# A change to a kernel

A Trainium2 kernel in raw Bass. Each change is traced through the code before it is run; then its result is given, and at the end why.

## The kernel

This version passes the check below. Parts that the changes do not touch are left out, as marked.

~~~python
from contextlib import ExitStack
import concourse.bass as bass
from concourse import mybir
F32 = mybir.dt.float32
BF16 = mybir.dt.bfloat16
F16 = mybir.dt.float16
F32R = mybir.dt.float32r
I32 = mybir.dt.int32
ACT = mybir.ActivationFunctionType
ALU = mybir.AluOpType
AX = mybir.AxisListType
ds = bass.ds
P = 128
D = 64
B, S = 64, 256
TOKENS = B * S
TILES = TOKENS // P
TPB = S // P
BIG = 1e30
def bc(ap, axis, n):
    shape = list(ap.shape)
    shape.insert(axis, n)
    return ap.unsqueeze(axis).broadcast_to(shape)
# ... lines 24 to 26 left out
def chain(eng, sem, i=0, per=0, base=0):
    n = [0]
    def link(ins):
        n[0] += 1
        ins.then_inc(sem, 1)
        eng.wait_ge(sem, base + i * per + n[0])
    link.count = n
    return link
class Stage:
# ... lines 36 to 41 left out
    def sb(self, name, shape, dt=F32):
        return self.ctx.enter_context(self.nc.sbuf_tensor(f"{self.name}_{name}", shape, dt))
    def ps(self, name, shape, dt=F32):
        return self.ctx.enter_context(self.nc.psum_tensor(f"{self.name}_{name}", shape, dt))
    def sem(self, name):
        s = self.nc.alloc_semaphore(f"{self.name}_{name}")
        self.sems.append(s)
        return s
# ... lines 50 to 55 left out
def constants(nc, g):
    with Stage(nc, "const") as st:
        made = st.sem("made")
        with nc.Block() as block:
            @block.gpsimd
            def _(pool):
# ... lines 62 to 65 left out
                nc.gpsimd.affine_select(out=g.ident[:], in_=g.ident[:], compare_op=ALU.not_equal, fill=1.0,
                                        base=0, pattern=[[-1, P]], channel_multiplier=1).then_inc(made, 1)
                pool.wait_ge(made, 4)
                nc.gpsimd.tensor_copy(g.identb[:], g.ident[:]).then_inc(made, 1)
                nc.gpsimd.iota(g.lane[:], pattern=[[0, 1]], base=0, channel_multiplier=1,
                               allow_small_or_imprecise_dtypes=True).then_inc(made, 1)
                pool.wait_ge(made, 6)
def embed(nc, g, ids, tables, W, b):
# ... lines 74 to 77 left out
    NG = len(groups)
# ... lines 79 to 85 left out
    with Stage(nc, "embed") as st:
# ... lines 87 to 97 left out
        parts = st.sb("parts", [P, NG, 3, D], BF16)
# ... lines 99 to 101 left out
        hot = st.sb("hot", [P, 2, NG, 512], BF16)
        bias = st.sb("bias", [P, D])
# ... lines 104 to 115 left out
        with nc.Block() as block:
# ... lines 117 to 125 left out
            def _(pool):
# ... lines 127 to 135 left out
                for n, grp in enumerate(groups):
                    for m in range(2):
                        half = sel[:, n, 64 * m:64 * m + 64]
                        k = grp[m] if len(grp) == 2 else grp[0]
                        then(nc.gpsimd.affine_select(out=half, in_=half, compare_op=ALU.is_equal, fill=0.0, base=-k,
                                                     pattern=[[0, 64]], channel_multiplier=1))
# ... lines 142 to 156 left out
            def _(v):
# ... lines 158 to 202 left out
                for i in range(NI):
# ... lines 204 to 207 left out
                    for k, s in enumerate((slice(0, WHOLE), slice(WHOLE, NG))):
                        v.wait_ge(spread_moved, 2 * i + k + 1)
                        vec.tensor_scalar(hot[:, i % 2, s, :], spread[:, i % 2, s, :], lane_in[:, k:k + 1], None,
                                          ALU.is_equal).then_inc(hot_full, 1)
# ... lines 212 to 257 left out
def entry_norms(nc, g, gamma, beta, edges, to):
    HT, QT, BUFS = 16, 32, 4
# ... lines 260 to 265 left out
    with Stage(nc, "entry") as st:
        mean, var, std, rstd, shift, gap = (st.sb(n, [P, 2, TILES]) for n in ("mean", "var", "std", "rstd", "shift", "gap"))
        gam, bet = st.sb("gamma", [P, D]), st.sb("beta", [P, D])
        pt = [st.ps(f"pt{k}", [P, HT // 2 * P]) for k in range(BUFS)]
# ... lines 270 to 274 left out
        def wait_normed(eng, n):
            if n in THEN_ACT:
                eng.wait_ge(normed_a, THEN_ACT.index(n) + 1)
            else:
                eng.wait_ge(normed_v, THEN_DVE.index(n) + 1)
        def quarter(q):
            return slice(q * QT, (q + 1) * QT)
        def place(n):
            return g.XT[:, n * (HT // 2) * P:(n + 1) * (HT // 2) * P]
        with nc.Block() as block:
# ... lines 285 to 294 left out
            def _(v):
                vec = nc.vector
                link = chain(v, own)
                def moments(k, s):
                    m, x, d = mean[:, k, s], var[:, k, s], gap[:, k, s]
                    even, odd = g.stats[:, s, 1], g.stats[:, s, 4]
# ... lines 301 to 320 left out
                def scales_then(q):
                    v.wait_ge(std_then, q + 1)
                    scales(1, quarter(q)).then_inc(scaled_then, 1)
# ... lines 324 to 327 left out
                for n in range(NG):
# ... lines 329 to 333 left out
                    if n % 2:
                        moments(1, quarter(n // 2)).then_inc(var_then, 1)
                    if n in (4, 6, 7):
                        scales_then((4, 6, 7).index(n))
                def out(n):
                    v.wait_ge(turned, n + 1)
                    vec.tensor_copy(place(n), pt[n % BUFS][:]).then_inc(out_v, 1)
# ... lines 341 to 350 left out
            def _(act):
                def root(k, s, done):
                    nc.scalar.activation(std[:, k, s], var[:, k, s], ACT.Sqrt, bias=g.eps[:], scale=1.0 / D).then_inc(done, 1)
# ... lines 354 to 364 left out
                def out(n):
                    act.wait_ge(turned, n + 1)
                    nc.scalar.copy(place(n), pt[n % BUFS][:]).then_inc(out_a, 1)
# ... lines 368 to 390 left out
            def _(pe):
                for n in range(NG):
# ... lines 393 to 398 left out
                    t.then_inc(turned, 1)
def closing_norm(nc, g, name, x, gamma, stored):
    HT, N2 = 16, D // 2
    BY_DVE, BY_ACT, BY_POOL = (0, 3, 7), (1, 4, 6), (2, 5)
    with Stage(nc, name) as st:
# ... lines 404 to 410 left out
        with nc.Block() as block:
# ... lines 412 to 416 left out
            def _(v):
# ... lines 418 to 427 left out
                even, odd = g.stats[:, :, 1], g.stats[:, :, 4]
# ... lines 429 to 445 left out
            def _(act):
                act.wait_ge(var_ready, 1)
                nc.scalar.activation(std[:], var[:], ACT.Sqrt, bias=g.eps[:], scale=1.0 / D).then_inc(std_ready, 1)
# ... lines 449 to 466 left out
def turned_norm(nc, g, name, src, keep=None, doubled=False, constant=False, known=False, again=None):
    HT = 16
    N2 = D // 2
    BUFS = 4
    if known:
        QT, BY_ACT, BY_POOL, BY_DVE = TILES, (1, 5), (3, 7), (0, 2, 4, 6)
        ORDER, OUT_DVE = (0, 3, 2, 1, 4, 7, 6, 5), (4, 7, 6)
    else:
        QT, BY_ACT, BY_POOL, BY_DVE = 2 * HT, (0, 2), (1, 3, 4), (5, 6, 7)
        ORDER, OUT_DVE = (0, 1, 2, 3, 4, 5, 6, 7), (5, 6)
    QUARTERS = TILES // QT
    OUT_ACT = tuple(n for n in ORDER if n not in OUT_DVE)
    ones = doubled or constant
    with Stage(nc, name) as st:
# ... lines 481 to 486 left out
        pt = [st.ps(f"pt{k}", [P, HT // 2 * P]) for k in range(BUFS)]
        params, own, ones_made, pool_own = (st.sem(n) for n in ("params", "vec_own", "ones_made", "pool_own"))
        var_ready, std_ready, scaled = st.sem("var_ready"), st.sem("std_ready"), st.sem("scaled")
        normed_a, normed_v, normed_p, turned, out_a, out_v, doubled_in = (
            st.sem(n) for n in ("normed_a", "normed_v", "normed_p", "turned", "out_a", "out_v", "doubled_in"))
# ... lines 492 to 498 left out
        def room_free(eng, n, mine):
            at = mine.index(n)
            if keep is None and at >= 2:
                eng.wait_ge(turned, ORDER.index(mine[at - 2]) + 1)
        def scale_known(eng, n):
            eng.wait_ge(scaled, n * HT // QT + 1)
        def out(eng, n, op, done):
            eng.wait_ge(turned, ORDER.index(n) + 1)
# ... lines 507 to 514 left out
        with nc.Block() as block:
            @block.sync
            def _(sp):
# ... lines 518 to 521 left out
                if doubled:
                    for n in ORDER:
# ... lines 524 to 528 left out
                        sp.dma_start(g.XT[D:P, s], g.XT[0:D, s]).then_inc(doubled_in, 16)
# ... lines 530 to 543 left out
            def _(v):
                vec = nc.vector
                link = chain(v, own)
                def gather(q, part):
                    for t in range(q * QT + part * HT, q * QT + (part + 1) * HT):
                        m = vec.bn_stats(stats[:, t, :], src[:, t, :])
                    return m
                def moments(q):
                    s = slice(q * QT, (q + 1) * QT)
                    even, odd = stats[:, s, 1], stats[:, s, 4]
                    vec.tensor_tensor(mean[:, s], even, odd, ALU.add)
                    vec.tensor_tensor(var[:, s], stats[:, s, 2], stats[:, s, 5], ALU.add)
                    link(vec.tensor_tensor(gap[:, s], even, odd, ALU.subtract))
# ... lines 557 to 564 left out
                    link(vec.reciprocal(rstd[:, s], gap[:, s]))
# ... lines 566 to 568 left out
                def scales(q):
                    s = slice(q * QT, (q + 1) * QT)
                    v.wait_ge(std_ready, q + 1)
                    link(vec.reciprocal(rstd[:, s], std[:, s]))
# ... lines 573 to 592 left out
                else:
                    for q in range(QUARTERS):
# ... lines 595 to 609 left out
            def _(act):
                def root(q):
                    s = slice(q * QT, (q + 1) * QT)
                    act.wait_ge(var_ready, q + 1)
                    if again is None:
                        nc.scalar.activation(std[:, s], var[:, s], ACT.Sqrt, bias=g.eps[:], scale=1.0 / D).then_inc(std_ready, 1)
                    else:
                        nc.scalar.activation(std[:, s], var[:, s], ACT.Sqrt).then_inc(std_ready, 1)
                def norm(n):
# ... lines 619 to 621 left out
                    for t in range(HT):
                        a = n * HT + t
                        m = nc.scalar.activation(to[:, t, first:], src[:, a, first:], ACT.Identity, bias=shift[:, a:a + 1],
                                                 scale=rstd[:, a:a + 1])
                    m.then_inc(normed_a, 1)
                def plain(to, x):
                    if again is not None:
                        return nc.scalar.activation(to, x, ACT.Identity, bias=gb[:, 1:2], scale=gb[:, 0:1])
                    return nc.scalar.copy(to, x)
# ... lines 631 to 650 left out
            def _(pe):
                if ones:
                    pe.wait_ge(ones_made, 1)
                for at, n in enumerate(ORDER):
                    for done, mine in ((normed_a, BY_ACT), (normed_p, BY_POOL), (normed_v, BY_DVE)):
                        if n in mine:
                            pe.wait_ge(done, mine.index(n) + 1)
                    if at >= BUFS:
                        free = ORDER[at - BUFS]
                        if free in OUT_ACT:
                            pe.wait_ge(out_a, OUT_ACT.index(free) + 1)
                        else:
                            pe.wait_ge(out_v, OUT_DVE.index(free) + 1)
                    for m in range(HT // 2):
                        t = nc.tensor.transpose(pt[at % BUFS][:, m * P:(m + 1) * P],
                                                place(n)[:, 2 * m:2 * m + 2, :].rearrange("p m d -> p (m d)"), g.ident[:])
                    t.then_inc(turned, 1)
def top2_steps(nc, v, link, st, L, G, E, hot, tmp):
    n, N = L.shape[0], L.shape[1]
    rev = st.sb("rev", [n, E])
    v1, v2, r, w1, w2 = (st.sb(x, [n, N]) for x in ("v1", "v2", "r", "w1", "w2"))
    made = st.sem("rev_made")
    diff_ready, exp_ready = st.sem("top2_diff"), st.sem("top2_exp")
    def pool_part(pool):
        nc.gpsimd.iota(rev[:], pattern=[[-1, E]], base=E, channel_multiplier=0,
                       allow_small_or_imprecise_dtypes=True).then_inc(made, 1)
    def act_part(act):
        act.wait_ge(diff_ready, 1)
        nc.scalar.activation(w2[:], v2[:], ACT.Exp).then_inc(exp_ready, 1)
    def one_hot(best):
        link(nc.vector.tensor_reduce(best[:], L, AX.X, ALU.max))
        link(nc.vector.tensor_tensor(hot, L, bc(best[:], 2, E), ALU.is_equal))
        link(nc.vector.tensor_tensor(tmp, hot, bc(rev[:], 1, N), ALU.mult))
        link(nc.vector.tensor_reduce(r[:], tmp, AX.X, ALU.max))
        link(nc.vector.tensor_tensor(hot, bc(rev[:], 1, N), bc(r[:], 2, E), ALU.is_equal))
    def vector_part():
        v.wait_ge(made, 1)
        one_hot(v1)
        link(nc.vector.tensor_copy(G, hot))
        link(nc.vector.scalar_tensor_tensor(L, hot, -3e38, L, ALU.mult, ALU.add))
        one_hot(v2)
        nc.vector.tensor_tensor(v2[:], v2[:], v1[:], ALU.subtract).then_inc(diff_ready, 1)
        v.wait_ge(exp_ready, 1)
        link(nc.vector.tensor_scalar(w1[:], w2[:], 1.0, None, ALU.add))
        link(nc.vector.reciprocal(w1[:], w1[:]))
        link(nc.vector.tensor_tensor(w2[:], w2[:], w1[:], ALU.mult))
        link(nc.vector.tensor_tensor(G, G, bc(w1[:], 2, E), ALU.mult))
        link(nc.vector.tensor_tensor(hot, hot, bc(w2[:], 2, E), ALU.mult))
# ... lines 699 to 718 stand in the diff
                sp.dma_start(w[D:P, :], Wr).then_inc(loaded, 16)
                sp.dma_start(bias[:], br.partition_broadcast(P)).then_inc(loaded, 16)
                ahead.sync(sp)
            @block.tensor
            def _(pe):
                pe.wait_ge(loaded, 48)
# ... lines 725 to 756 stand in the diff
AHEAD_OF_UNITS = 8
class GateSplit:
    def __init__(self, nc, g, st, E, scratch, tiles=TILES):
        self.nc, self.g, self.E, self.tiles = nc, g, E, tiles
        self.g3 = g.GT[:, TOKENS // 2:].rearrange("p (t c) -> p t c", c=D)[:, 0:tiles]
        self.rest = scratch[:, 0:tiles]
        self.pt = [st.ps(f"gt{k}", [P, 8 * P], BF16) for k in range(2)]
        self.split, self.turned, self.moved, self.zeroed = (
# ... lines 765 to 779 stand in the diff
            if c >= 2:
                pe.wait_ge(self.moved, c - 1)
            for m in range(min(8, self.tiles // 2 - 8 * c)):
                pair = self.g3[:, 16 * c + 2 * m:16 * c + 2 * m + 2, :].rearrange("p t c -> p (t c)")
                t = self.nc.tensor.transpose(self.pt[c % 2][:, m * P:(m + 1) * P], pair, self.g.identb[:])
            t.then_inc(self.turned, 1)
    def scalar(self, act):
        for c in range(-(-self.tiles // 16)):
            act.wait_ge(self.turned, c + 1)
            n = min(8, self.tiles // 2 - 8 * c) * P
            self.nc.scalar.copy(self.g.GT[:, c * 8 * P:c * 8 * P + n], self.pt[c % 2][:, 0:n]).then_inc(self.moved, 1)
class ExpertTables:
    def __init__(self, nc, st, W1, W2, b1=None, b2=None, Wg=None):
        E, _, F = W1.shape
        self.nc, self.E, self.F, self.gated = nc, E, F, Wg is not None
        self.sources = W1, W2, b1, b2, Wg
        self.w1 = st.sb("w", [P, E, F])
        self.wg = st.sb("wg", [P, E, F]) if self.gated else None
        self.w2 = st.sb("w2", [F, E, D])
        self.b1s, self.b2f = (None, None) if self.gated else (st.sb("b1", [F, E]), st.sb("b2f", [P, D]))
        self.pick = st.sb("pick", [P, E, P], BF16)
        self.loaded, self.cleared, self.picked = st.sem("loaded"), st.sem("cleared"), st.sem("picked")
        self.LOADS = 5 if self.gated else 10
    def sync(self, sp):
        W1, W2, b1, b2, Wg = self.sources
        E, halves, loaded = self.E, (slice(0, D), slice(D, P)), self.loaded
        for half in halves:
            sp.dma_start(self.w1[half], W1.rearrange("e d f -> d e f")).then_inc(loaded, 16)
        if self.gated:
            for half in halves:
                sp.dma_start(self.wg[half], Wg.rearrange("e d f -> d e f")).then_inc(loaded, 16)
        sp.dma_start(self.w2[:], W2.rearrange("e f d -> f e d")).then_inc(loaded, 16)
        if not self.gated:
            with self.nc.allow_non_contiguous_dma(reason="small bias, turned"):
                sp.dma_start(self.b1s[:], b1.rearrange("e f -> f e")).then_inc(loaded, 16)
            sp.wait_ge(self.cleared, 2)
            for base in (0, D):
                for n in range(3):
                    sp.dma_start(self.b2f[base + n * E:base + (n + 1) * E, :], b2).then_inc(loaded, 16)
    def gpsimd(self, pool):
        pick = self.pick
        self.nc.gpsimd.memset(pick[:].rearrange("p e q -> p (e q)").bitcast(F32), 0.0).then_inc(self.cleared, 1)
        if not self.gated:
            self.nc.gpsimd.memset(self.b2f[:], 0.0).then_inc(self.cleared, 1)
        pool.wait_ge(self.cleared, 1 if self.gated else 2)
        done = 0
        for base in (0, D):
            for n in range(3):
                self.nc.gpsimd.affine_select(out=pick[:], in_=pick[:], compare_op=ALU.not_equal, fill=1.0, base=-base - n * self.E,
                                             pattern=[[-1, self.E], [0, P]], channel_multiplier=1).then_inc(self.picked, 1)
                done += 1
                pool.wait_ge(self.picked, done)
class ExpertSort:
    def __init__(self, nc, g, st, W1, W2, W3):
        self.nc, self.g = nc, g
        self.sources = W1, W2, W3
        self.E = E = W1.shape[0]
# ... lines 837 to 849 left out
        rest = self.g.XT[:, TOKENS // 2:TOKENS // 2 + (2 * SORTED - TILES) * D].rearrange("p (t c d) -> p t c d", c=2, d=D)
        self.back = [whole[:, 8 * k:8 * k + 8] if 16 * k < TILES else rest[:, 8 * k - TILES // 2:8 * k + 8 - TILES // 2]
# ... lines 852 to 858 left out
        for half in (slice(0, D), slice(D, P)):
# ... lines 860 to 880 left out
        vec, t = self.nc.vector, slice(8 * k, 8 * k + 8)
# ... lines 882 to 887 left out
def route_sorted(nc, g, name, Wr, br, sort, ahead):
    E, COUNT, DENSE = sort.E, sort.COUNT, TILES - SORTED
    with Stage(nc, name) as st:
        lg, gt = st.sb("L", [P, TILES, E]), st.sb("G", [P, DENSE, E])
        L, G = lg[:], gt[:]
        w, bias, rev = (st.sb(n, [P, E]) for n in ("w", "bias", "rev"))
        PAIRS = TILES // 2
        parts_n = max(1, PAIRS * E // 512)
        step = PAIRS // parts_n
        banks = st.ps("logits", [P, 2, 3 * 512])[:]
        pl = banks.rearrange("p k n -> p (k n)")[:, 0:TILES * E].rearrange("p (k m e) -> p k m e", k=2, e=E)
        ranks = banks[:, :, 0:SORTED * E].rearrange("p k (t e) -> p k t e", e=E)
        best, r, total, mx = (st.sb(x, [P, TILES]) for x in ("best", "r", "total", "mx"))
        both, below, all_ones = st.sb("both", [P, SORTED, E], BF16), st.sb("below", [P, P], BF16), st.sb("all_ones", [P, P], BF16)
        count, end, base = (st.sb(n, [P, E]) for n in ("count", "end", "base"))
        count_i = st.sb("count_i", [P, E], I32)
        number, expert = st.sb("number", [P, COUNT]), st.sb("expert", [P, COUNT])
        room = g.XT[:, TOKENS // 2:]
        n = SORTED * E
        hots = room[:, 0:2 * n].rearrange("p (c t e) -> p c t e", c=2, e=E)
        hot, tmp = (room[:, 2 * n + k * TILES * E:2 * n + (k + 1) * TILES * E].rearrange("p (t e) -> p t e", e=E) for k in range(2))
        at = 2 * n + 2 * TILES * E
# ... lines 910 to 914 left out
        place = lg[:].rearrange("p t e -> p (t e)")[:, COUNT * E:COUNT * E + 2 * SORTED].rearrange("p (c t) -> p c t", c=2)
        reach = lg[:].rearrange("p t e -> p (t e)")[:, 0:COUNT * E].rearrange("p (j e) -> p j e", e=E)
        loaded, own, part_full, shifted, exped, made = (
            st.sem(x) for x in ("loaded", "vec_own", "part_full", "shifted", "exped", "made"))
        both_ready, ranked = st.sem("both_ready"), st.sem("ranked")
        gates = GateSplit(nc, g, st, E, tmp, DENSE)
        with nc.Block() as block:
            @block.sync
            def _(sp):
                sp.dma_start(w[0:D, :], Wr).then_inc(loaded, 16)
                sp.dma_start(w[D:P, :], Wr).then_inc(loaded, 16)
                sp.dma_start(bias[:], br.partition_broadcast(P)).then_inc(loaded, 16)
# ... lines 927 to 929 left out
            def _(pe):
                pe.wait_ge(loaded, 48)
                for m in range(PAIRS):
                    for odd in range(2):
                        half = slice(D * odd, D * odd + D)
                        mm = nc.tensor.matmul(pl[:, odd, m, :], g.XT[half, m * P:(m + 1) * P], w[half, :], start=True, stop=True)
                    if (m + 1) % step == 0:
                        mm.then_inc(part_full, 1)
# ... lines 938 to 940 left out
                for k, m in ((1, all_ones), (0, below)):
                    for at in range(0, SORTED, per):
                        part = slice(at, min(at + per, SORTED))
                        mm = nc.tensor.matmul(ranks[:, k, part, :], m[:], both[:, part, :], start=True, stop=True)
                    mm.then_inc(ranked, 1)
                gates.tensor(pe)
            @block.vector
            def _(v):
# ... lines 949 to 951 left out
                pairs = L.rearrange("p (m two) e -> p two m e", two=2)
                for n in range(parts_n):
                    v.wait_ge(part_full, n + 1)
                    c = slice(n * step, (n + 1) * step)
                    for odd in range(2):
                        link(vec.tensor_tensor(pairs[:, odd, c, :], pl[:, odd, c, :], bc(bias[:], 1, step), ALU.add))
                link(vec.tensor_reduce(mx[:], L, AX.X, ALU.max))
                vec.tensor_tensor(L, L, bc(mx[:], 2, E), ALU.subtract).then_inc(shifted, 1)
# ... lines 960 to 1012 left out
            def _(pool):
                nc.gpsimd.iota(rev[:], pattern=[[-1, E]], base=E, channel_multiplier=0,
                               allow_small_or_imprecise_dtypes=True).then_inc(made, 1)
                nc.gpsimd.iota(number[:], pattern=[[1, COUNT]], base=0, channel_multiplier=0,
                               allow_small_or_imprecise_dtypes=True).then_inc(made, 1)
# ... lines 1018 to 1020 left out
                nc.gpsimd.affine_select(out=below[:], in_=below[:], compare_op=ALU.is_ge, fill=0.0, base=-1,
                                        pattern=[[1, P]], channel_multiplier=-1).then_inc(made, 1)
# ... lines 1023 to 1026 left out
            def _(act):
                act.wait_ge(shifted, 1)
                nc.scalar.activation(L, L, ACT.Exp).then_inc(exped, 1)
                gates.scalar(act)
def sorted_experts(nc, g, name, sort):
# ... lines 1032 to 1035 left out
    with Stage(nc, name) as st:
# ... lines 1037 to 1042 left out
        pt, yt = st.ps("pt", [P, 512]), st.ps("yt", [P, 512])
# ... lines 1044 to 1052 left out
        with nc.Block() as block:
# ... lines 1054 to 1077 left out
            def _(pe):
                def turn(j):
                    pe.wait_ge(loaded[j % NX], 16 * (j // NX + 1))
                    if j:
                        pe.wait_ge(x_moved, j)
                    nc.tensor.matmul(pt[:, 0:P], xs[:, j % NX].rearrange("p a d -> p (a d)"), g.ident[:], start=True, stop=True).then_inc(x_turned, 1)
# ... lines 1084 to 1117 left out
            def _(act):
                def move_y(j):
# ... lines 1120 to 1122 left out
                    nc.scalar.copy(yT[:, j % 2, :], yp[j % 2][:, 0:P]).then_inc(y_moved, 1)
# ... lines 1124 to 1132 left out
            def _(v):
                vec = nc.vector
                def move_x(j):
# ... lines 1136 to 1138 left out
                    vec.tensor_copy(xT[:, j % 2, :], pt[:, 0:P]).then_inc(x_moved, 1)
# ... lines 1140 to 1156 left out
def experts(nc, g, name, tables, target=None, hide=0, measure=False, first_block=0, blocks=None, spread=None, collect=None, result=None):
    E, F, gated = tables.E, tables.F, tables.gated
    U = 512
    NB = TOKENS // (2 * U) if blocks is None else blocks
    NU = NB * E
    SLOTS = 1 if gated else 2
    w1, wg, w2, b1s, b2f, pick, LOADS = (tables.w1, tables.wg, tables.w2, tables.b1s, tables.b2f, tables.pick, tables.LOADS)
    loaded, picked = tables.loaded, tables.picked
    halves = [slice(0, D), slice(D, P)]
    with Stage(nc, name) as st:
        if not gated:
            rest = st.sb("b2rest", [P, D])
# ... lines 1169 to 1181 left out
        with nc.Block() as block:
# ... lines 1183 to 1209 left out
            def _(pe):
# ... lines 1211 to 1219 left out
                def first(u):
                    if u >= SLOTS:
                        pe.wait_ge(act_done, u - SLOTS + 1)
                    hidden(u, w1, hp[u % SLOTS]).then_inc(hp_full, 1)
# ... lines 1224 to 1273 left out
            def _(act):
                act.wait_ge(loaded, 16 * LOADS)
                def move_y(i):
# ... lines 1277 to 1279 left out
                    nc.scalar.copy(yT[:], yp[:]).then_inc(y_moved, 1)
# ... lines 1281 to 1343 left out
def allocate(nc, ctx):
    g = Shared()
    def sb(name, shape, dt=F32):
        return ctx.enter_context(nc.sbuf_tensor(name, shape, dt))
    g.H = sb("H", [P, TILES, D])
    g.X = sb("X", [P, TILES, D])
    g.part_room = nc.alloc_sbuf_tensor_at("part_room", [P, TOKENS // 4], F32R, offset=nc.sbuf_base - TOKENS * D * 4 // P)
    g.XT = sb("XT", [P, TOKENS])
    g.GT = sb("GT", [P, TOKENS], BF16)
    g.hot_room = nc.alloc_sbuf_tensor_at("hot_room", [P, 5 * 1024], F32R, offset=nc.sbuf_base - 2 * TOKENS + 12 * 1024)
    g.ident, g.ones = sb("ident", [P, P]), sb("ones", [P, P])
    g.identb = sb("identb", [P, P], BF16)
# ... lines 1356 to 1358 left out
def attn0(nc, g, I, pairs):
# ... lines 1360 to 1362 left out
    with Stage(nc, "attx") as kept:
        xs = kept.sb("xs", [P, TILES, W])
        entry_norms(nc, g, I["L0_tok_gamma"], I["L0_tok_beta"], I["L2_ffn_edge_index"], xs[:, :, 0:D])
        with Stage(nc, "atta") as st:
# ... lines 1367 to 1375 left out
            pt, op = st.ps("pt", [P, TPB, S]), st.ps("op", [P, 512])
# ... lines 1377 to 1383 left out
            with nc.Block() as block:
# ... lines 1385 to 1396 left out
                def _(pe):
# ... lines 1398 to 1419 left out
                    def turn(b):
                        pe.wait_ge(prob_ready, b + 1)
                        if b:
                            pe.wait_ge(probT_ready, b)
                        for j in range(TPB):
                            for q in range(TPB):
                                m = nc.tensor.transpose(pt[:, j, q * P:(q + 1) * P], prob[:, b % 2, q, j * P:(j + 1) * P], g.ident[:])
                        m.then_inc(turned, 1)
                    def weigh(b):
                        pe.wait_ge(probT_ready, b + 1)
                        if b:
                            pe.wait_ge(o_added, b)
                        for q in range(TPB):
                            for j in range(TPB):
                                m = nc.tensor.matmul(sums[:, q, :], probT[:, b % 2, j, q * P:(q + 1) * P], xs[:, b * TPB + j, :],
                                                     start=j == 0, stop=j == TPB - 1)
                        m.then_inc(o_full, 1)
# ... lines 1437 to 1446 left out
                def _(act):
                    def exps(b):
                        act.wait_ge(max_ready, b + 1)
                        if b >= 2:
                            act.wait_ge(turned, b - 1)
                        for q in range(TPB):
                            m = nc.scalar.activation(prob[:, b % 2, q, :].rearrange("p (a k) -> p a k", a=TPB), score_region(b)[:, :, q, :],
                                                     ACT.Exp, bias=nm[:, b % 2, q:q + 1], scale=scale)
                        m.then_inc(prob_ready, 1)
# ... lines 1456 to 1501 left out
def attn2(nc, g, q, I):
# ... lines 1503 to 1505 left out
    NB = 4
# ... lines 1507 to 1542 left out
        next_shift, next_wrap, later, following, has, end, row, node = (ends_room[:, n] for n in range(8))
# ... lines 1544 to 1658 left out
                def weigh(b, hp):
                    pe.wait_ge(probT_ready, 4 * b + hp + 1)
                    if hp == 0 and b:
                        pe.wait_ge(o_moved, b)
                    for j in range(TPB):
                        for n, half in enumerate(halves):
                            m = nc.tensor.matmul(op[half, 0:S], xB[:, b % NB, j, (2 * hp + n) * D:(2 * hp + n + 1) * D],
                                                 probT[:, hp % 2, n, j, :], start=hp + j == 0, stop=hp == HP - 1 and j == 1)
                    m.then_inc(pv_done, 1)
# ... lines 1668 to 1713 left out
                def exps(b, hp):
                    act.wait_ge(max_ready, 4 * b + hp + 1)
                    if 4 * b + hp >= 2:
                        act.wait_ge(totaled, 4 * b + hp - 1)
                    for n in range(2):
                        for a in range(TPB):
                            m = nc.scalar.activation(prob[:, hp % 2, n, a, :], sc[(0, 1, 1, 0)[hp]][:, n, a * S:(a + 1) * S], ACT.Exp,
                                                     bias=nm[:, b % 2, n, hp, a:a + 1])
                    m.then_inc(summed, 1)
# ... lines 1723 to 1864 left out
def attn1(nc, g, I):
    turned_norm(nc, g, "ln_attb", g.H, constant=True)
    HEADS, DH, NEIGHBOURS = 8, 8, 31
    SORT_ROUNDS = HIDDEN["attb"] // SORT_A_ROUND
    SETS, GROUPS, ROWS = 2, 4, 32
    NB = 4
# ... lines 1871 to 1875 left out
    with Stage(nc, "attb") as st:
        w, first_row, bias = st.sb("w", [P, 3 * D]), st.sb("first_row", [P, 3 * D]), st.sb("bias", [P, 3 * D])
# ... lines 1878 to 1903 left out
        LOADS = 16 * 5 + 16 * HEADS
# ... lines 1905 to 1998 left out
                def weigh(b):
                    for u in range(2):
                        for s in range(SETS):
                            for c, lane in enumerate(lanes):
                                at = (GROUPS * s + c) * ROWS - DH * s
                                m = nc.tensor.matmul(o_p[lane, u, :], vz[:, b % NB, u, at:at + ROWS], prob[:, c, u, s, :],
                                                     start=s == 0, stop=s == SETS - 1)
                    m.then_inc(o_full, 1)
# ... lines 2007 to 2031 left out
                def exps(b):
                    act.wait_ge(st_full, b + 1)
                    if b:
                        act.wait_ge(o_full, b)
                    nc.scalar.activation(g.X[:, 0:TILES // 4, :].rearrange("p t d -> p (t d)"), r2[:].rearrange("p c n -> p (c n)"), ACT.Exp,
                                         scale=scale).then_inc(prob_ready, 1)
# ... lines 2038 to 2132 left out
def attn3(nc, g, I):
    turned_norm(nc, g, "ln_attd", g.H, known=True)
    HEADS, DH = 8, 8
    SETS, GROUPS, ROWS = 2, 4, 32
    NB = 4
    halves = [slice(0, D), slice(D, P)]
    lanes = [slice(ROWS * c, ROWS * c + ROWS) for c in range(GROUPS)]
    with Stage(nc, "attd") as st:
        w = st.sb("w", [P, 3 * D])
        both = st.sb("both", [P, 3 * D])
# ... lines 2143 to 2168 left out
        LOADS = 16 * 4 + 16 * HEADS
# ... lines 2170 to 2233 left out
                def weigh(b):
                    pe.wait_ge(decayed, b + 1)
                    pe.wait_ge(qd_ready, b + 1)
                    if b:
                        pe.wait_ge(o_moved, b)
                    for a in range(TPB):
                        for s in range(SETS):
                            for c, lane in enumerate(lanes):
                                nc.tensor.matmul(o_p[lane, a, :], head_values(b, a, s, c), prob[:, b % 2, c, a, s * P:(s + 1) * P],
                                                 start=s == 0, stop=a == 0 and s == SETS - 1)
                    for s in range(SETS):
                        for lane in lanes:
                            m = nc.tensor.matmul(o_p[lane, 1, :], state[lane, b % 2, s, :], qd[lane, b % NB, s, :],
                                                 start=False, stop=s == SETS - 1)
                    m.then_inc(o_full, 1)
# ... lines 2249 to 2361 left out
        self.E = E = W1.shape[0]
# ... lines 2363 to 2367 left out
        E = self.E
# ... lines 2369 to 2378 left out
def sequence_experts(nc, g, name, pairs, Wr, br, b1, b2, target, hide, beta):
    E = pairs.E
    NB, NH = 6, 3
# ... lines 2382 to 2385 left out
        w, bias = st.sb("w", [P, E]), st.sb("bias", [B, E])
        b1s, b2s = st.sb("b1", [E, P]), st.sb("b2", [E, 2, D])
        rev = st.sb("rev", [B, E])
# ... lines 2389 to 2391 left out
        rw, load, tmp = (st.sb(n, [B, 1, E]) for n in ("rw", "load", "tmp"))
# ... lines 2393 to 2608 left out
        self.plus, self.minus, self.turn = st.sb("plus", [P, 8]), st.sb("minus", [P, 8]), st.sb("turn", [P, 6])
# ... lines 2610 to 2641 left out
        self.at = {"vector": 0, "sync": 0}
# ... lines 2643 to 2657 left out
        vec = self.nc.vector
        link = chain(v, self.signs_own)
# ... lines 2660 to 2668 left out
        vec, n = self.nc.vector, self.at["vector"]
# ... lines 2670 to 2785 left out
class Gat:
    def __init__(self, nc, g, ctx):
        def sb(name, shape, dt=F32):
            return ctx.enter_context(nc.sbuf_tensor("gat_" + name, shape, dt))
# ... lines 2790 to 2797 left out
        at = D * CH
# ... lines 2799 to 2825 left out
    def logits(self, nc, ctx):
        def sb(name, shape):
            return ctx.enter_context(nc.sbuf_tensor("gat_" + name, shape, F32))
        self.a_dst = sb("a_dst", [P, TILES, HEADS2])
        flat = self.late_room
        self.moments, self.rstd = flat[:, 0:2 * TILES].rearrange("p (t s) -> p t s", s=2), flat[:, 2 * TILES:3 * TILES]
# ... lines 2832 to 2863 left out
        parts = st.sb("parts", [P, 2])
        count, hot, tri = st.sb("count", [P, P]), st.sb("hot", [P, 2, P]), st.sb("tri", [P, P])
        iota = st.sb("iota", [P, P])
        tot, ones = st.sb("tot", [P, TILES]), st.sb("ones", [P, TILES])
        count_p, sums_p = st.ps("count_p", [P, P]), st.ps("sums_p", [P, 2, TILES])
        made, own, floats, sampled, hot_ready, counted, copied, summed = (
            st.sem(n) for n in ("made", "vec_own", "floats", "sampled", "hot_ready", "counted", "copied", "summed"))
# ... lines 2871 to 2954 left out
GROUPS, WIDEST = len(GROUP_SIZES), max(GROUP_SIZES)
# ... lines 2956 to 2959 left out
BLOCKS = 4
# ... lines 2961 to 2971 left out
        self.turned = room[:, 2].bitcast(F16)[:, 0:len(self.blocks) * P]
        self.pt = st.ps("places", [P, 2 * 512])
        self.table = q.t_place
        self.split, self.placed, self.places_turned, self.places_moved, self.places_out = (
            st.sem(n) for n in ("split", "placed", "places_turned", "places_moved", "places_out"))
        self.OUT = 32
    def vector(self, v):
        vec = self.nc.vector
        whole = self.whole.bitcast(I32)
        vec.tensor_scalar(whole.rearrange("p (n c) -> p n c", c=ON_PE), self.src, LOW_BITS, None,
                          ALU.logical_shift_right).then_inc(self.split, 1)
        v.wait_ge(self.split, 1)
        vec.tensor_copy(self.place, whole).then_inc(self.placed, 1)
    def tensor(self, pe):
        pe.wait_ge(self.placed, 1)
        for n, (at, width) in enumerate(self.blocks):
            m = self.nc.tensor.transpose(self.pt[0:width, n * P:(n + 1) * P], self.place[:, at:at + width], self.g.ident[:])
        m.then_inc(self.places_turned, 1)
    def scalar(self, act):
        act.wait_ge(self.places_turned, 1)
        full, (_, width) = len(self.blocks) - 1, self.blocks[-1]
        for a, b, rows in ((0, 512, P), (512, full * P, P), (full * P, (full + 1) * P, width)):
            if b > a:
                m = self.nc.scalar.copy(self.turned[0:rows, a:b], self.pt[0:rows, a:b])
        m.then_inc(self.places_moved, 1)
    def sync(self, sp):
        full, (at, width) = len(self.blocks) - 1, self.blocks[-1]
# ... lines 2999 to 3002 left out
def node_logits(nc, g, q):
    with Stage(nc, "nodes") as st:
        PARTS, PAIRS = 4, TILES // 2
# ... lines 3006 to 3071 left out
    def __init__(self, st, parts, C, decay=None, reset=None):
# ... lines 3073 to 3087 left out
    def sums(self, v, link, out, before, keep, values, weights=None):
# ... lines 3089 to 3106 left out
def edge_softmax(nc, g, q, att_src):
    C, W = CHUNK, CHUNK + 1
    NI = CHUNKS // 2
    PARTS, BANKS, LANE_SLOTS = 2, WIDEST, GROUPS // 2
# ... lines 3111 to 3126 left out
        at = HEADS2 * W + C + CH
# ... lines 3128 to 3131 left out
        hot = g.hot_room[:].rearrange("p (s b t e) -> p s b t e", s=2, b=BLOCKS, t=WIDEST)
        parts = g.part_room[:].rearrange("p (s b u c) -> p s b u c", s=PARTS, b=BLOCKS, c=CH)
# ... lines 3134 to 3136 left out
        at = TOKENS // 2 + 2 * WIDEST * WIDE
# ... lines 3138 to 3146 left out
        (split, numbered, powers, att_in, hot_ready, bank_full, fetched_in, halved, selected, pe_passed, act_passed, dve_passed, bits_ready) = (
            st.sem(n) for n in ("split", "numbered", "powers", "att_in", "hot_ready", "bank_full", "fetched_in", "halved", "selected",
                                "pe_passed", "act_passed", "dve_passed", "bits_ready"))
        first_in, firsts_out = (st.sem(n) for n in ("first_in", "firsts_out"))
        cleared, own, idx_ready, rows_used, passed, diff_ready, exped, sums_ready, state_ready, starts_used = (
            st.sem(n) for n in ("cleared", "vec_own", "idx_ready", "rows_used", "pool_passed", "diff_ready", "exped",
                                "sums_ready", "state_ready", "starts_used"))
# ... lines 3154 to 3260 left out
                def exps(c):
                    act.wait_ge(diff_ready, c + 1)
                    nc.scalar.activation(weights, diff[:, 0], ACT.Exp)
                    nc.scalar.activation(inp_s[:, 0, :, 1:], diff[:, 0], ACT.Exp).then_inc(exped, 1)
                    nc.scalar.activation(decay[:, :, 1:], diff[:, 1], ACT.Exp).then_inc(exped, 1)
# ... lines 3266 to 3342 left out
                def logits(c, k, i):
                    link = chain(v, own, c, PER, 0)
                    now = q.keep[:, ds(c * C, C)]
                    vec.tensor_scalar(reset[:, :, 1:], bc(now, 1, HEADS2), -1.0, BIG, ALU.add, ALU.mult)
                    link(vec.tensor_copy(keep, now))
                    v.wait_ge(starts_in[k], 16 * i + 16)
                    for h in range(HEADS2):
                        m = vec.tensor_tensor_scan(a_dst[:, k, h, :], keep, starts[:, k, :, h], a_dst[:, 1 - k, h, C - 1:C],
                                                   ALU.mult, ALU.add)
                    m.then_inc(starts_used, 1)
                    v.wait_ge(starts_used, c + 1)
                    v.wait_ge(selected, (c + 1) * GROUPS + 2)
                    values = rows[:, k, BY_DMA:, 0:CH]
                    link(vec.tensor_tensor(prod, values.rearrange("p t (h e) -> p t h e", h=HEADS2),
                                           bc(att_p.rearrange("p (h e) -> p h e", h=HEADS2), 1, ON_PE), ALU.mult))
                    link(vec.reduce_sum(rows[:, k, BY_DMA:, CH:TAB], prod, AX.X))
                    assert link.count[0] == FIRST
# ... lines 3360 to 3462 left out
        loaded, moved, own, diff_ready, exped, done, first_in, weighed, merged_ready, stored = (
            st.sem(n) for n in ("loaded", "moved", "vec_own", "diff_ready", "exped", "done", "first_in",
                                "weighed", "merged_ready", "stored"))
# ... lines 3466 to 3533 left out
def merged_experts(nc, g, q, b_gat, gamma, beta, tables):
    E, F, U = tables.E, tables.F, 512
    GROUPS, GT = 4, TILES // 4
    NB = TOKENS // (2 * U)
    NU, PER = NB * E, NB * E // 4
    w1, w2, b1s, b2f, pick = tables.w1, tables.w2, tables.b1s, tables.b2f, tables.pick
# ... lines 3540 to 3548 left out
        at = 2 * TILES * HEADS2
# ... lines 3550 to 3552 left out
        L, G, hot, tmp = (spare[:, at + k * TILES * E:at + (k + 1) * TILES * E].rearrange("p (t e) -> p t e", e=E) for k in range(4))
# ... lines 3554 to 3557 left out
        rev = spare[:, at + 3 * CH:at + 3 * CH + E]
        rest = st.sb("b2rest", [P, D])
# ... lines 3560 to 3564 left out
        g3 = g.GT[:, TOKENS // 2:].rearrange("p (t c) -> p t c", c=D)
        own, loaded, rev_made, diff_ready, exped, var_ready, logged, std_ready, gap_ready, gap_exped = (
            st.sem(n) for n in ("vec_own", "params_in", "rev_made", "diff_ready", "exped", "var_ready", "logged", "std_ready",
                                "gap_ready", "gap_exped"))
# ... lines 3569 to 3746 left out
                def one_hot(best, s):
                    link(vec.tensor_reduce(best[:, s], L[:, s], AX.X, ALU.max))
                    link(vec.tensor_tensor(hot[:, s], L[:, s], bc(best[:, s], 2, E), ALU.is_equal))
                    link(vec.tensor_tensor(tmp[:, s], hot[:, s], bc(rev, 1, GT), ALU.mult))
                    link(vec.tensor_reduce(r[:, s], tmp[:, s], AX.X, ALU.max))
                    link(vec.tensor_tensor(hot[:, s], bc(rev, 1, GT), bc(r[:, s], 2, E), ALU.is_equal))
# ... lines 3753 to 3905 left out
~~~

## The check

Each version is built for the chip and then run in the instruction-level simulator with its race detector on. The run must end, and the outputs must be finite and agree with the reference within bounds. A version can fail by a data race, a semaphore race, a deadlock, NaN or inf, wrong values, a read of memory that it has not written, or a refusal by the build. The simulator fills memory that was never written with NaN and refuses most reads of bytes that still belong to an earlier tile.

## Change 1, to the kernel above

~~~diff
--- before.py
+++ after.py
@@ -699,20 +699,22 @@
         link(nc.vector.tensor_tensor(G, G, hot, ALU.add))
     return vector_part, pool_part, act_part
 def route(nc, g, name, Wr, br, E, ahead):
+    QUARTERS = 4
+    PAIRS, QT = TILES // 2, TILES // QUARTERS
+    QP = QT // 2
     with Stage(nc, name) as st:
         lg, gt = st.sb("L", [P, TILES, E]), st.sb("G", [P, TILES, E])
-        L, G = lg[:], gt[:]
-        w = st.sb("w", [P, E])
-        bias = st.sb("bias", [P, E])
-        PAIRS = TILES // 2
-        parts_n = max(1, PAIRS * E // 512)
-        step = PAIRS // parts_n
-        pl = st.ps("logits", [P, 2, PAIRS, E])
+        w, bias, rev = (st.sb(n, [P, E]) for n in ("w", "bias", "rev"))
+        v1, v2, r, w1, w2 = (st.sb(x, [P, TILES]) for x in ("v1", "v2", "r", "w1", "w2"))
+        pl = st.ps("logits", [P, QUARTERS, 2, 512 // 2])
         loaded, own, part_full = st.sem("loaded"), st.sem("vec_own"), st.sem("part_full")
-        hot, tmp = g.X[:, :, 0:E], g.X[:, :, E:2 * E]
-        gates = GateSplit(nc, g, st, E, tmp)
+        made, diff_ready, exp_ready = st.sem("rev_made"), st.sem("top2_diff"), st.sem("top2_exp")
+        gates = GateSplit(nc, g, st, E, g.X[:, :, E:2 * E])
+        def quarter(q):
+            return slice(q * QT, (q + 1) * QT)
+        def logits(q, odd):
+            return pl[:, q, odd, 0:QP * E].rearrange("p (m e) -> p m e", e=E)
         with nc.Block() as block:
-            parts = {}
             @block.sync
             def _(sp):
                 sp.dma_start(w[0:D, :], Wr).then_inc(loaded, 16)
@@ -725,32 +727,73 @@
                 for m in range(PAIRS):
                     for odd in range(2):
                         half = slice(D * odd, D * odd + D)
-                        mm = nc.tensor.matmul(pl[:, odd, m, :], g.XT[half, m * P:(m + 1) * P], w[half, :], start=True, stop=True)
-                    if (m + 1) % step == 0:
+                        mm = nc.tensor.matmul(logits(m // QP, odd)[:, m % QP, :], g.XT[half, m * P:(m + 1) * P], w[half, :], start=True, stop=True)
+                    if (m + 1) % QP == 0:
                         mm.then_inc(part_full, 1)
-                gates.tensor(pe)
+                for c in range(2 * QUARTERS):
+                    if c % 2 == 0:
+                        pe.wait_ge(gates.split, c // 2 + 1)
+                    if c >= 2:
+                        pe.wait_ge(gates.moved, c - 1)
+                    gates.turn(c)
             @block.vector
             def _(v):
+                vec = nc.vector
                 link = chain(v, own)
                 v.wait_ge(loaded, 48)
-                pairs = L.rearrange("p (m two) e -> p two m e", two=2)
-                for n in range(parts_n):
-                    v.wait_ge(part_full, n + 1)
-                    c = slice(n * step, (n + 1) * step)
+                v.wait_ge(made, 1)
+                def one_hot(s, best):
+                    L, hot, tmp = lg[:, s], g.X[:, s, 0:E], g.X[:, s, E:2 * E]
+                    link(vec.tensor_reduce(best[:, s], L, AX.X, ALU.max))
+                    link(vec.tensor_tensor(hot, L, bc(best[:, s], 2, E), ALU.is_equal))
+                    link(vec.tensor_tensor(tmp, hot, bc(rev[:], 1, QT), ALU.mult))
+                    link(vec.tensor_reduce(r[:, s], tmp, AX.X, ALU.max))
+                    link(vec.tensor_tensor(hot, bc(rev[:], 1, QT), bc(r[:, s], 2, E), ALU.is_equal))
+                def choose(q):
+                    s = quarter(q)
+                    L, G, hot = lg[:, s], gt[:, s], g.X[:, s, 0:E]
+                    pairs = L.rearrange("p (m two) e -> p two m e", two=2)
+                    v.wait_ge(part_full, q + 1)
                     for odd in range(2):
-                        link(nc.vector.tensor_tensor(pairs[:, odd, c, :], pl[:, odd, c, :], bc(bias[:], 1, step), ALU.add))
-                vec, parts["pool"], parts["act"] = top2_steps(nc, v, link, st, L, G, E, hot, tmp)
-                vec()
-                gates.vector(v, link, G)
+                        m = vec.tensor_tensor(pairs[:, odd], logits(q, odd), bc(bias[:], 1, QP), ALU.add)
+                    link(m)
+                    one_hot(s, v1)
+                    vec.tensor_copy(G, hot)
+                    link(vec.scalar_tensor_tensor(L, hot, -3e38, L, ALU.mult, ALU.add))
+                    one_hot(s, v2)
+                    vec.tensor_tensor(v2[:, s], v2[:, s], v1[:, s], ALU.subtract).then_inc(diff_ready, 1)
+                def weigh(q):
+                    s = quarter(q)
+                    G, hot = gt[:, s], g.X[:, s, 0:E]
+                    v.wait_ge(exp_ready, q + 1)
+                    link(vec.tensor_scalar(w1[:, s], w2[:, s], 1.0, None, ALU.add))
+                    link(vec.reciprocal(w1[:, s], w1[:, s]))
+                    link(vec.tensor_tensor(w2[:, s], w2[:, s], w1[:, s], ALU.mult))
+                    vec.tensor_tensor(G, G, bc(w1[:, s], 2, E), ALU.mult)
+                    link(vec.tensor_tensor(hot, hot, bc(w2[:, s], 2, E), ALU.mult))
+                    link(vec.tensor_tensor(G, G, hot, ALU.add))
+                    gates.vector(v, link, G, s)
+                for q in range(QUARTERS):
+                    choose(q)
+                    weigh(q)
             @block.gpsimd
             def _(pool):
-                parts["pool"](pool)
+                nc.gpsimd.iota(rev[:], pattern=[[-1, E]], base=E, channel_multiplier=0,
+                               allow_small_or_imprecise_dtypes=True).then_inc(made, 1)
                 gates.gpsimd()
                 ahead.gpsimd(pool)
             @block.scalar
             def _(act):
-                parts["act"](act)
-                gates.scalar(act)
+                def exps(q):
+                    act.wait_ge(diff_ready, q + 1)
+                    nc.scalar.activation(w2[:, quarter(q)], v2[:, quarter(q)], ACT.Exp).then_inc(exp_ready, 1)
+                for q in range(QUARTERS - 1):
+                    exps(q)
+                gates.move(act, 0)
+                gates.move(act, 1)
+                exps(QUARTERS - 1)
+                for c in range(2, 2 * QUARTERS):
+                    gates.move(act, c)
 SORTED, SLOTS_TILE = 72, 2 * P
 SORTED_PARTS = SORTED // 8
 FIRST_DENSE = (TILES - SORTED) // 16 + 1
@@ -765,15 +808,24 @@
             st.sem(n) for n in ("gates_split", "gates_turned", "gates_moved", "gates_zeroed"))
     def gpsimd(self):
         self.nc.gpsimd.memset(self.g.GT[:, TOKENS // 2:].bitcast(F32), 0.0).then_inc(self.zeroed, 1)
-    def vector(self, eng, link, G):
+    def vector(self, eng, link, G, s=slice(None)):
         v, E = self.nc.vector, self.E
-        hi, mid, lo = (self.g3[:, :, n * E:(n + 1) * E] for n in range(3))
+        rest = self.rest[:, s]
+        hi, mid, lo = (self.g3[:, s, n * E:(n + 1) * E] for n in range(3))
         eng.wait_ge(self.zeroed, 1)
         link(v.tensor_copy(hi, G))
-        link(v.tensor_tensor(self.rest, G, hi, ALU.subtract))
-        link(v.tensor_copy(mid, self.rest))
-        link(v.tensor_tensor(self.rest, self.rest, mid, ALU.subtract))
-        v.tensor_copy(lo, self.rest).then_inc(self.split, 1)
+        link(v.tensor_tensor(rest, G, hi, ALU.subtract))
+        link(v.tensor_copy(mid, rest))
+        link(v.tensor_tensor(rest, rest, mid, ALU.subtract))
+        v.tensor_copy(lo, rest).then_inc(self.split, 1)
+    def turn(self, c):
+        for m in range(8):
+            pair = self.g3[:, 16 * c + 2 * m:16 * c + 2 * m + 2, :].rearrange("p t c -> p (t c)")
+            t = self.nc.tensor.transpose(self.pt[c % 2][:, m * P:(m + 1) * P], pair, self.g.identb[:])
+        t.then_inc(self.turned, 1)
+    def move(self, act, c):
+        act.wait_ge(self.turned, c + 1)
+        self.nc.scalar.copy(self.g.GT[:, c * 8 * P:(c + 1) * 8 * P], self.pt[c % 2][:]).then_inc(self.moved, 1)
     def tensor(self, pe):
         pe.wait_ge(self.split, 1)
         for c in range(-(-self.tiles // 16)):
~~~

### Trace

1. Hunks, in order.
 - `route` setup: QUARTERS=4, PAIRS=64, QT=32, QP=16. `rev, v1, v2, r, w1, w2` are now allocated here. `pl` goes from `[P, 2, PAIRS, E]` to `[P, QUARTERS, 2, 512 // 2]`. Semaphores `made, diff_ready, exp_ready` are new here. Helpers `quarter` and `logits` are added.
 - Tensor queue: matmul output becomes `logits(m // QP, odd)[:, m % QP, :]`, `part_full` rises every 16 pairs, and the transposes become an inline loop of 8.
 - Vector queue: `choose(q)` and `weigh(q)` per quarter of 32 tiles.
 - Pool and scalar queues: the iota is inlined; `exps` and `gates.move` are interleaved.
 - `GateSplit.vector` takes a slice `s`; `turn` and `move` are new.

2. Space and shapes. `pl` is 4·2·256 fp32 = 8 KiB per partition, four banks. `gt0` and `gt1` are 1024 bf16 = 2 KiB, one bank each. Six of eight banks are used. The SBUF names equal those `top2_steps` made, so there is no growth there. `pl[:, q, odd, 0:QP * E]` has 16·E elements and must fit in 256, so E ≤ 16. The value of E is not printed. The rearrange then gives [P,16,E], matching `pairs[:, odd]` from [P,32,E] and `bc(bias[:], 1, QP)`.

3. Does the vector queue read a bank still being written by TensorE? Quarter q occupies fp32 elements 512q to 512q+511, which is exactly bank q. `part_full` reaches 1 after m=15, odd=1; 2 after m=31; 4 after m=63. The Trainium skill's PSUM page says matmuls complete in program order, so the increment on the last one covers the 32 before it. `v.wait_ge(part_full, q + 1)` therefore leaves TensorE in bank q+1 or later, or in the `gt` banks. These two engines are apart.

4. Do TensorE's own writes conflict within a bank? The lines are `half = slice(D * odd, D * odd + D)` and `nc.tensor.matmul(logits(m // QP, odd)[:, m % QP, :], g.XT[half, ...], w[half, :], ...)`. For m=0, odd=0 the operands lie on partitions 0–63, so the row tile starts at 0; output is bank 0, columns 0 to E-1, all 128 partitions. For m=0, odd=1 the operands lie on partitions 64–127, so the row tile starts at 64; output is bank 0, columns 256 to 256+E-1, all 128 partitions. Nothing stands between the two.
 The middle trip m=31 gives bank 1 for both; m=63 gives bank 3 for both. Every even/odd pair shares one bank and all four quadrants.

5. Is that pairing ordered by the queue? The Trainium skill's TensorE page says matmuls on different row groups run concurrently, a few ns apart at the start. Its PSUM page says different row tiles may not access one bank at once, that software must keep them apart, and that two such writes of one tiling mode into one bank × quadrant raise a collision at four or more fp32 columns, with wrong sums at one or two. In-order completion does not remove overlap of the streams. There is no semaphore between the odd=0 and odd=1 matmuls.

6. Was the same true before? The old output was `pl[:, odd, m, :]`, with stride PAIRS·E between the halves. At E=16 that is 1024 fp32, so odd=0 used banks 0–1 and odd=1 banks 2–3; at E=8 it is 512, banks 0 and 1. The halves never shared a bank for those sizes. Only at E=4 would they have shared one. `route_sorted` keeps `(k m e)` with k outermost, again parting the halves by bank. `attn2` likewise indexes `sc[...][:, n, a * S:...]`, one 512-wide bank per n. So the change removes a separation that the printed layouts hold. Clearing of written bits by `start=True` does no harm, because each group is a single matmul and nothing accumulates.

7. Can the queues deadlock? Scalar: exps 0, 1, 2, move 0, move 1, exps 3, moves 2–7. Vector: weigh(0) waits `exp_ready` 1, which exps(0) gives after `diff_ready` 1; the same holds for 1 and 2. Move 0 needs `turned` 1; TensorE's c=0 needs `split` 1, given at the end of weigh(0). Move 1 needs `turned` 2, still under split 1. Then exps(3) gives `exp_ready` 4. TensorE at c=2 wants split 2 and moved 1; at c=7 split 4 and moved 6. All are supplied, with no cycle.

8. Are the `gt` banks reused safely? Turn c writes `pt[c % 2]` after `moved` ≥ c-1, so move c-2 is complete. `move` writes GT columns 1024c to 1024c+1023, at most 8191; `g3` starts at column 8192. Turn c reads tiles 16c to 16c+15, inside quarter c//2, whose `lo` copy increments `split`; the zero fill is ordered through `zeroed`.

9. Vector dependences. In `choose`, `vec.tensor_copy(G, hot)` has no link, but the next linked `scalar_tensor_tensor` does, and the vector queue is strict FIFO, so the wait on the later completion covers the copy before `weigh` reads G. The same covers `tensor_tensor(G, G, w1)` ahead of the linked `hot` multiply, and the odd=0 bias add ahead of `link(m)`. `rest` and `hot` are sliced by `s`, so the unlinked `lo` read of one quarter meets no write by the next. `rev` is covered by `v.wait_ge(made, 1)`.

10. Scalar against vector on `w2` and `v2`: exps(q) reads v2 after the subtract's `diff_ready`, and weigh(q) reads w2 after `exp_ready`. Quarters are disjoint. Each of these semaphores has one producing queue, so no semaphore race is visible.

11. Weighing. Semaphores, slices, shapes and slot reuse all close. What remains is step 4: pairs of matmuls from row tiles 0 and 64 into the same bank and quadrants with no wait between, from the first pair on. The forecast is a PSUM bank conflict, met in the logits loop. The doubt is whether the detector judges two writes on one queue this way, and the unprinted E (only 4 would have made the old layout share a bank too). If it does not, the version should pass.

Verdict before the run: it fails with a data race (chance of passing: 40 in 100).

### Result

The version failed with a data race.

~~~text
PsumBankConflict: PSUM bank conflict (core 0): PE WRITE(routa_logits) and the earlier PE WRITE(routa_logits) both use PSUM bank 0, partitions 0-31, and nothing orders them: the earlier instruction is PE instruction #1676 and engine PE is only synchronized with PE instructions through #1675. PSUM collision: two Tensor Engine matmuls from different row tiles (stationary operands at SBUF partitions 0 and 64, tiling mode 64x128) write the same PSUM bank quadrant (partitions 0-127 and 0-127) without ordering. The PE array runs different row tiles of one tiling mode concurrently; on trn2 this is NRT error 1004 (PSUM_COLLISION) at 4 or more fp32 columns per matmul and silently wrong sums at 1-2 columns.
Prior Instruction I-5543 :  PE Matmult wait:S[routa_loaded]>=48 out=[dt.float32@routa_logits_set:[[2048, 128], [1, 8]]] in=[dt.float32@routa_w_set:[[8, 64], [1, 8]], dt.float32@XT_set:[[16384, 64], [1, 128]]] start_tensor_calc=True stop_tensor_calc=True tile_size=(64, 128) tile_position=(0, 0) 
Current Instruction I-5544 :  PE Matmult out=[dt.float32@routa_logits_set+256:[[2048, 128], [1, 8]]] in=[dt.float32@routa_w_set+512:[[8, 64], [1, 8]], dt.float32@XT_set+1048576:[[16384, 64], [1, 128]]] start_tensor_calc=True stop_tensor_calc=True tile_size=(64, 128) tile_position=(64, 0) 
~~~

## Trying a fix

Step 4 found this: PE I-5543 and I-5544 write `routa_logits` at offsets 0 and +256 in bank 0, from row tiles 0 and 64. The `512 // 2` layout caused it. Separate banks for `odd` suffice; alternating two pairs fits, provided TensorE waits for Vector before reuse.

~~~diff
--- before.py
+++ after.py
@@ -707,12 +707,13 @@
         w, bias, rev = (st.sb(n, [P, E]) for n in ("w", "bias", "rev"))
         v1, v2, r, w1, w2 = (st.sb(x, [P, TILES]) for x in ("v1", "v2", "r", "w1", "w2"))
-        pl = st.ps("logits", [P, QUARTERS, 2, 512 // 2])
+        pl = st.ps("logits", [P, 2, 2, 512])
         loaded, own, part_full = st.sem("loaded"), st.sem("vec_own"), st.sem("part_full")
         made, diff_ready, exp_ready = st.sem("rev_made"), st.sem("top2_diff"), st.sem("top2_exp")
+        part_read = st.sem("part_read")
         gates = GateSplit(nc, g, st, E, g.X[:, :, E:2 * E])
         def quarter(q):
             return slice(q * QT, (q + 1) * QT)
         def logits(q, odd):
-            return pl[:, q, odd, 0:QP * E].rearrange("p (m e) -> p m e", e=E)
+            return pl[:, q % 2, odd, 0:QP * E].rearrange("p (m e) -> p m e", e=E)
         with nc.Block() as block:
             @block.sync
@@ -726,4 +727,6 @@
                 pe.wait_ge(loaded, 48)
                 for m in range(PAIRS):
+                    if m % QP == 0 and m // QP >= 2:
+                        pe.wait_ge(part_read, m // QP - 1)
                     for odd in range(2):
                         half = slice(D * odd, D * odd + D)
@@ -757,5 +760,6 @@
                     for odd in range(2):
                         m = vec.tensor_tensor(pairs[:, odd], logits(q, odd), bc(bias[:], 1, QP), ALU.add)
-                    link(m)
+                    m.then_inc(part_read, 1)
+                    v.wait_ge(part_read, q + 1)
                     one_hot(s, v1)
                     vec.tensor_copy(G, hot)
~~~

Row tiles 0 and 64 now write different banks. Quarters 2 and 3 wait for `part_read` 1 and 2, so Vector has left the reused pair; neither count depends on a later TensorE event, so no cycle forms. PSUM stays at four logits banks plus two `gt` banks. Risks are the one added semaphore and a later fault in the quartered gate split that the early stop hid; both look small. Chance of passing: 87 in 100.

The patched version passed the check.

The run confirms that the check accepts the separate banks for `odd` and the reuse guarded by `part_read`; the patched version was not run on a chip. The patch cures the fault and keeps the quartered pipeline. It gives up some lead: TensorE may not start quarter q+2 before VectorE has read quarter q. The wait was not tested apart from the new layout, so its need is not proven by this run. It follows from the code: quarter q+2 writes the banks of quarter q, and no other wait holds TensorE back until VectorE has read them.

## Why change 1 failed

The deciding rule is in the message and on the Trainium skill's PSUM page: different row tiles of one tiling mode run concurrently and must not write the same bank and quadrant unordered. Before the change, `[P, 2, PAIRS, E]` gave each half 64·8 = 512 fp32, one whole bank, so `odd` chose the bank.

A run on a chip would be harmed too: at 8 columns the PSUM page gives error 1004 (not run).

The trace in hindsight. Steps 4 and 5 decided it.

Step 6's "Only at E=4 would they have shared one" is false: the old half was 64·E wide, so any E below 8 puts the start of the odd half in bank 0. Step 11 repeats it.

Step 3's "covers the 32 before it" should be 31 before it in quarter 0, 32 with itself.

Step 6's bank claim for `attn2` rests on the left-out shape of `sc`, and the one for `route_sorted` on its unprinted E.

The failing run settles both doubts of step 11: E is 8, and the check does judge two writes on one queue. The pass of the patched version agrees with steps 7 to 10, which found no second fault in the queues, the `gt` banks or the quartered slices.

To carry over. When a PSUM layout is reordered, recompute the bank of each matmul from the new strides, and check that no two matmuls from different row tiles of one tiling mode (here stationary operands at partitions 0 and 64) write the same bank and quadrant unordered. Queue order alone does not order them.
